# A change to a kernel

A Trainium2 kernel in raw Bass. Each change is traced through the code before it is run; then its result is given, and at the end why.

## The inputs

From the reference program:

~~~python
kernel_name = 'mk_perceiver_d1_seqx_r4_9be328'
~~~

The reference program's inputs, by name, type and shape:

~~~text
x: float32 [16, 64, 256]
ctx_1024: float32 [16, 1601, 256]
L0_xattn_Wq: float32 [256, 256]
L0_xattn_bq: float32 [256]
L0_xattn_Wk: float32 [256, 256]
L0_xattn_bk: float32 [256]
L0_xattn_Wv: float32 [256, 256]
L0_xattn_bv: float32 [256]
L0_xattn_Wo: float32 [256, 256]
L0_xattn_bo: float32 [256]
L0_attn_Wqkv: float32 [256, 768]
L0_attn_bqkv: float32 [768]
L0_attn_Wout: float32 [256, 256]
L0_attn_bout: float32 [256]
L0_ffn_wg: float32 [256, 8]
L0_ffn_W: float32 [8, 256, 256]
L0_ffn_b: float32 [8, 256]
~~~

## The kernel

This version passes the check below. Parts that the changes do not touch are left out, as marked.

~~~python
import numpy as np
import concourse.bass as bass
from concourse import mybir
from contextlib import ExitStack
P = 128
D = 256
KT = D // P
HEADS = 16
DH = D // HEADS
B = 16
SQ = 64
SK = 1601
NCH = -(-SK // P)
SKP = SK + SK % 2
LAST = SK - (NCH - 1) * P
HP = HEADS // 2
TILES = B * SQ // P
E = 8
CAP = B * SQ // E
EPS = 1e-5
VW = 66
OW = 65
NPAR = 4
NSB = 2
FRONTS, LANES = 3, 2
LAST_SLOT_FRONT = 5
SPOT_BATCH = 4
BY_SLOT = 5
SLOT_PARTS = 6
GROUPS = ((0, 3), (3, 5), (5, 6), (6, 7), (7, 8))
SLOTS = E * CAP
SEL = 72
C_ID, C_TRI, C_MASK, C_J, C_DESC, C_ROPE = 0, 128, 256, 264, 266, 274
NCONST = C_ROPE + 2 * DH
NPIECE = -(-SK // 512)
KUNITS = KT * NPIECE
VUNITS = -(-NCH // 2)
NREAL = KUNITS + VUNITS
# ... lines 39 to 45 stand in the diff
    if b == 0:
        return FIRST_ORDER
    return EVEN_ORDER if b % 2 == 0 and b < B - 2 else ODD_ORDER
KV_BASE = [sum(len(kv_order(a)) for a in range(b)) for b in range(B + 1)]
KV_AT = {(b, u): KV_BASE[b] + n for b in range(B) for n, u in enumerate(kv_order(b))}
KV_BANK = {x: (n if n < KV_BASE[1] else n - KV_BASE[1]) % (4 if n < KV_BASE[1] else 2) for x, n in KV_AT.items()}
KV_BEFORE = {x: max((n for y, n in KV_AT.items() if n < KV_AT[x] and KV_BANK[y] == KV_BANK[x]), default=-1) for x in KV_AT}
FIRST_V = next(u for u in ODD_ORDER if u >= KUNITS)
def act_frees(b, u):
    return u in (NREAL, NREAL + 2) or (b == 0 and KUNITS <= u < NREAL)
HIGHS = [x for x in KV_AT if x[1] < NREAL and not act_frees(*x)]
HIGH_AT = {x: n for n, x in enumerate(HIGHS)}
FREE_AT = {x: sum(act_frees(*y) == act_frees(*x) for y, m in KV_AT.items() if m <= n) for x, n in KV_AT.items()}
SHIFT_POS = [25, NM - 1]
PE_PROGRAM = [
    ("KKKKKKKKKKKKKmmKmmKmKmKmmKmKmKmmKmKmmmKKmmKmKmmKmKmmKKmmKmKmmsKmsmsKmsmsKmwsmswmwsKsmswmwwmKmsswmKwm"
     "wssmKsmswmwswmsmKsmsmwwsmswmwsmsKmwmsswmKmwwwswswwwswsKmmsswwmKsmswwKmssmKwwmssmwwmKmmsKmmswKmmssKwm"
     "swsmwwmswsKmsmwKmsKmsswmwmKmsswwKmwwwmKwsmKsKmswsmwwsmsKmmssKwmwsmswwmKswmwmwwssKmsmKmwswmmsKmsswwmm"
     "sKsmmswwwsKmKmsswmwmKswmmKmswKswwwmwKswKswwsmmKsmmsKmsmsKwmwwswwmsmKsKwsmKssmKswswmmKmmwwssmKswmmwKm"
     "swwswmswmwwssmKwswmmsKmmwKmKwwmwwswKsKssKsKssmwmKmwsmswwmsmKmwswwmwsmKswmsKmwssmwmKmsmKwsmsmwwwssmKm"
     "wmsswwKmssKmmKmsmwwKmmwwwwKwwsmKsKssKmswsmKmswswmmKmsKsmwwmsKKmmsKswsmmwwswsmwmsKmKmswmKswswmmwsKwms"
     "wwsmwKsmmKsmmsKmmwwwwKwswmwKsswKssmKmssmwKsmwwmssmwKswmmwswsmwKswwsmmKmmKssKmmwwsswwmwmKwmsKsmwwmssK"
     "msmKmmsKmwwmKwmswwKmwsKssKsmsmwKwmssmKswsKwmmswwwmswmKsmsKmsswwwmmswsKmwmKmKmsmKwwsmswwmKswswmmsKmss"
     "wmKmmsKmmwwKwwwsmwKsswKswsmKsmmsKsmwswwwmsmsKmKwmswmwwsmswwKmssmKmwswsmKswmwmKmmswKmsKmmsswwmwsmsKms"
     "mKmmwwwKwwswmwKsswKssmmKmwssmKswmswwmsKsmKswwmmsswwKwsmwsKwwmsmKwmssmKsmmKmwmsKwwsmsmwKwmmssKmKmmKmm"
     "wwwsKwmswKswsKwswKmmssKwssmwwwsmwswmsmKmswwsmKsmwKsmmKmKwmswmsmKmswmwsmsKwwmwmKmssmKmssmKwwmmwwssKww"
     "wmKswmKssKsmmwswsKmssmwwmwsswmKmssmKwmwwwsswmwKsKsmsmKsmKsmmKmmwwwKmsswmwwwKwsmsmKmssmKmsmKmmwwwKwww"
     "msKssKswwsKmsmsKmwsmKmwsmwsmwwwKsmmsKmwsmswwwmsmKsswmmKmswsmwKmswwmsmsKsmKsmmwKsmsKmKwwwmwwmwKmwswKs"
     "wsmwmsKsmsKssmKmwmwwsmwwsKswmmswsKmwsmswwmKswmsmwsKmmKmsswwmwsKmmswKmwmKsswmKswwswmKmwKmmKswmKssmmws"
     "wwsmsKmsmsKwmmwsswmwwmswKwsmKmsmKmswsmmKmssmwwmwsmwswmsmKmwswsmwmsKmsmwswmsZmwswwsAwswwwwssOswsAwsww"
     "ssOswswwswswsswwswssswwsHsswwsJHswwsTJAVOTSVwwwwwSPPwHwwWJVAP2PTOoWSA2HOoJPPhVTHlWVJS2AToOhSPPhlWPl2"
     "PHAocWOJAV2OHToJhSHhlTlVJcVPTPSWSPP2Wo2PPoxhWlxghcxglx2gcogFhFlFFFFcFFFFFF", 1),
]
ACT_PROGRAM = [
    ("KKgKKKKKKKKKKKKKKgKKKKKKKKKKKKRKKReKeeeeKeKeeKeeKeeeeeeKKeeeeeeKeeReeKReeeKeKeeKeeKeeKeKeeKeKeeeegeK"
     "eKeeeKeKKeeRKRKeeeeKeeKeeKeKeeeKeeeKeeKeeKeeeKKeeKReKeKRKeeeKeKeeeKeKeeKKeeeKeKeeKeeKeeeegeeKeKeRKKR"
     "KeeKeeKeKeeKeeeeKeKeeKeeeKeeKeeKeeeKKeeKKRKeRKeeKeKeeKeeKeKKeKeeKeeeeeKKeeegeKeKeeeKeKRKeRKeeeKeeeKe"
     "KeeeKeeKeeKKeeeKeKeeKeKeKeeKKeRKReKeeeKeeKeKeeeKeKeeKeeKeeKeKeegeKeeKeeKeKRKeReKeeKeeKeKeeeKeeeKeKee"
     "KeKeKeeKeKeeeKeeKRKeRKeeKeeeKeeeKeKeeKeeKeeKeeKKeeKeegeKKeeKKReKeRKeeeKKeeKeeeeeKeKeKeKeKeeeKKeeKeee"
     "KeKeeKRKReeKeeKeeKeeeeeKeeKKeeKeKeKKeeegeKeeKeKKReKeReKeeKeeKeeKeeKeeeKeeKeeKeKeeKeeeKKeeKKeKReRKeee"
     "KeKeeeKKeeeeKeeeeKeKKeeeKeeKeKeKeKKeKReeRKeeeKeeKeeKeeKeKeeeKeKeeeeeZKeeeKeReeReeeAeeeeeAeeeeeeeeeee"
     "eeHeeeHeeBATVTBVEEPPHEEVA2PTPBAH2EEPfPHViBTV2ABTEEfPPifEEPi2PAHlAV2HBTffHiTiBElVEVPTPBEEPP2EE2PPxhfi"
# ... lines 88 to 94 stand in the diff
     "mmKmKKKmKvmKmmKmmmmKmKkmmmKmKmammKmKmmKmmKmmmmKmKKKvmmKmmKmKmmKzmmmKamKmmmKmmKmmKjmmKKmmmKmmKmKKKKvm"
     "KmmmKmmmKKmmmKmmKmmKmmmmKKmmmKmmmaKmKKmKKmmvmmKKmmmmKmKmaKmmmKmmKmKmjmmKmKmmmKmmKmKKKKvmKmamKmmmmKmm"
     "KmmKmmmKmmmKmKmmKmmmKmKmKKmKmKmKmvmKmmmKKmmmmmaKmmKmKmmmKmKmKmmmKKmmKmKmKmmKvmmKmmKmKmmmmKmmmKmmmmmm"
     "KmKmmmKmaZpvppppXDXGDNpGLpNTLppTpXDGMMUUNaMMULUWvTXDxGWdNMgMLUUnXDGTNxLadgWTnMMUxUdXgDMnMUGUWN1xL3WX"
# ... lines 99 to 105 stand in the diff
]
def program(parts):
    return "".join(letters * times for letters, times in parts)
def max_unit(m):
    half, nth = divmod(m, 4 * FULL + 1)
    if nth < 4 * FULL:
        return [(0, 4 * half + nth // FULL, nth % FULL)]
    rest = SK - FULL * 512
    return [(j * rest, 4 * half + j, FULL) for j in range(4)]
def q_at(hp):
    return 2 * (hp % 4) + hp // 4
def front_pos(m):
    return m + (m >= SHIFT_POS[0])
FRONT = [m for m in range(MUNITS)]
FRONT.insert(SHIFT_POS[0], MUNITS)
FRONT.append(MUNITS + 1)
BATCHES = range(B)
GPS_CHUNKS, LAST_GPS = list(range(NCH)), [3, 6, 9]
GPS_LOW = [(b, k) for b in BATCHES for k in range(NCH) if k in (GPS_CHUNKS if b < B - 1 else LAST_GPS)]
DVE_LOW = [(b, k) for b in BATCHES for k in range(NCH) if (b, k) not in GPS_LOW]
GPS_COUNT = {unit: n + 1 for n, unit in enumerate(GPS_LOW)}
DVE_COUNT = {unit: n + 1 for n, unit in enumerate(DVE_LOW)}
SPLIT = 801
def piece(n):
    return n * 512, min(512, SK - n * 512)
def keys_of(k):
    return k * P, (P if k < NCH - 1 else LAST)
ONES2 = float(np.array([0x3F803F80], np.uint32).view(np.float32)[0])
def wait(eng, sem, value):
    if value > 0:
        eng.wait_ge(sem, value)
def low_quarters(u):
    n0, nn = piece(u % NPIECE) if u < KUNITS else (2 * (u - KUNITS) * P, min(2 * P, SK - 2 * (u - KUNITS) * P))
    return 2 if n0 + nn <= SPLIT else 4
def build(nc, x, ctxT, wqT, wkT, wvT, bqk, woT, wqkv, wout, brows, wg, weT, be, consts, ones2, out):
    f32, bf16 = mybir.dt.float32, mybir.dt.bfloat16
    ALU, ACT, AX = mybir.AluOpType, mybir.ActivationFunctionType, mybir.AxisListType
    ctx = ExitStack()
    with ctx:
        def sb(name, shape, dt=f32):
            return ctx.enter_context(nc.sbuf_tensor(name, shape, dt))
        def sem(name):
            return ctx.enter_context(nc.semaphore(name))
        cst = sb("cst", [P, NCONST])
        ident, tri = cst[:, C_ID:C_ID + P], cst[:, C_TRI:C_TRI + P]
        mask8, jmask = cst[:, C_MASK:C_MASK + 8], cst[:, C_J:C_J + 2]
        desc, rope = cst[:, C_DESC:C_DESC + E], cst[:, C_ROPE:C_ROPE + 2 * DH]
        ident_bf = sb("ident_bf", [P, P], bf16)
        ones_bf, tri_bf = sb("ones_bf", [P, P], bf16), sb("tri_bf", [P, P], bf16)
        half_neg = sb("half_neg", [P, TILES])
        x_all = sb("x_all", [P, TILES * D])
        att_all = sb("att_all", [P, TILES * D])
        cbuf = [sb(f"cbuf{p}", [P, KT, SK]) for p in range(2)]
        clow = [sb(f"clow{p}", [P, KT, SKP], bf16) for p in range(2)]
        khigh = sb("khigh", [P, KT, SKP], bf16)
        klow = sb("klow", [P, KT, SKP], bf16)
        kstack = [sb(f"kstack{p}", [P, HP, SKP], bf16) for p in range(2)]
        vstack = [sb(f"vstack{p}", [P, NCH, HP, VW], bf16) for p in range(2)]
        qstack = [sb(f"qstack{p}", [P, HP, P], bf16) for p in range(2)]
        prob = [sb(f"prob{p}", [P, HP * P]) for p in range(NPAR)]
        plow = [sb(f"plow{p}", [P, HP * P], bf16) for p in range(NPAR)]
        maxes = sb("maxes", [P, HP, NPIECE])
        mwords = sb("mwords", [P, 96 + 3 * HP])
        mcell = mwords[:, 96:].rearrange("p (h c) -> p h c", c=3)
        mhalves = mcell.rearrange("p h c -> p (h c)").bitcast(bf16).rearrange("p (h c) -> p h c", c=6)
        mparts = [mwords[:, 3 * hp + 1:3 * hp + 99].bitcast(bf16)[:, 1::2] for hp in range(HP)]
        oparts = sb("oparts", [P, 2, 4, 64])
        orec = sb("orec", [P, 2, 4])
        w_f = [att_all[:, n * KT * D:(n + 1) * KT * D].rearrange("p (k n) -> p k n", k=KT) for n in range(2)]
        w_hi = [sb(f"w_hi{n}", [P, KT, D], bf16) for n in range(2)]
        w_lo = [sb(f"w_lo{n}", [P, KT, D], bf16) for n in range(2)]
        bcol = sb("bcol", [P, 2, KT])
        bvcol = sb("bvcol", [P, 2, KT])
        bq4 = sb("bq4", [P, KT])
        wq_sb = sb("wq_sb", [P, KT, D])
        h0 = sb("h0", [P, D])
        h0T = sb("h0T", [P, KT, P])
        qbd = [sb(f"qbd{n}", [P, 2 * KT, P], bf16) for n in range(2)]
        q_dram = nc.dram_tensor("q_blocks", [2, B, P, KT * P], bf16, kind="Internal").ap()
        st0 = sb("st0", [P, 6])
# ... lines 186 to 217 left out
        f_T = [carve(D, keys_rooms) for _ in lanes]
        f_x, f_rows = [carve(D, keys_rooms) for _ in lanes], [carve(D, keys_rooms) for _ in lanes]
        f_high, f_low = ([carve(D // 2, keys_rooms) for _ in lanes] for _ in range(2))
        dense = range(TILES - BY_SLOT)
        b_high, b_low = ([carve(D // 2) for _ in dense] for _ in range(2))
        sc, kbd_flat = ([carve(4 * D) for _ in lanes] for _ in range(2))
        vbd = [carve(2 * HP * 2 * (DH + 1)).rearrange("p (b h j d) -> p b h j d", b=2, h=HP, j=2) for _ in fronts]
        sqT = [carve(D) for _ in lanes]
        a2, res, h2 = ([carve(D) for _ in lanes] for _ in range(3))
        y = [carve(D) for _ in dense]
# ... lines 228 to 235 left out
        b_T = [carve_late(D) for _ in lanes]
# ... lines 237 to 248 left out
        group_of = lambda t: next(g for g, (a, b) in enumerate(GROUPS) if a <= t < b)
        x2_kept = [carve_late(D) for _ in range(BY_SLOT)] + [carve_late(D, 4) for _ in dense]
        back = [kbd_flat[2][:, n * D:(n + 1) * D] for n in range(4)] + [sc[2][:, 1, n * D:(n + 1) * D] for n in range(2)]
        slot_rows = [carve_late(2 * D, 1) for _ in range(E // 2)]
        s_high, s_low = ([carve_late(D, 1).bitcast(bf16).rearrange("p (n c) -> p n c", c=P) for _ in lanes] for _ in range(2))
# ... lines 254 to 256 left out
        zeros = att_all[:, (TILES - 1) * D:TILES * D]
        x2_of = lambda t: x2_kept[t]
        def lane_tiles(name, shape):
            return [sb(f"{name}_{n}", shape) for n in lanes]
        smax, srec = (lane_tiles(n, [P, HEADS]) + [carve_late(HEADS)] for n in ("smax", "srec"))
        stats, mv, ve, rs = ({a: lane_tiles(n + a, shape) for a in "12"} for n, shape in
                             (("stats", [P, 6]), ("mv", [P, 2]), ("ve", [P, 1]), ("rs", [P, 1])))
        for rows, n in ((stats, 6), (mv, 2), (ve, 1), (rs, 1)):
            rows["1"].append(carve_late(n))
        lg, ex, eq, keep, spare_row = (carve_late(TILES * E, 3).rearrange("p (t e) -> p t e", e=E) for _ in range(5))
        wgt = carve_late(len(dense) * E, 3).rearrange("p (t e) -> p t e", e=E)
        mask = sb("mask", [P, TILES, E], bf16)
        spot = sb("spot", [P, 1 + BY_SLOT])
        slot = carve_late(TILES).bitcast(mybir.dt.int32)
        kept, total, spare, weight, lmax, lsum, first, gate = (carve_late(TILES, 3) for _ in range(8))
        by_tile = lambda rows, a, b: rows[:, a:b].unsqueeze(2).to_broadcast([P, b - a, E])
        desc_of = lambda a, b: desc.unsqueeze(1).to_broadcast([P, b - a, E])
        ps_kv = ctx.enter_context(nc.psum_tensor("ps_kv", [P, 2, 512], f32))
        ps_front = ctx.enter_context(nc.psum_tensor("ps_front", [P, 2, 512], f32))
        ps_score = ctx.enter_context(nc.psum_tensor("ps_score", [P, NSB, 512], f32))
        ps_out = ctx.enter_context(nc.psum_tensor("ps_out", [P, 2, 512], f32))
        f_bank = [[pair[:, n, :] for n in range(2)] for pair in (ps_kv, ps_front, ps_score)]
        b_bank = [[ps_out[:, n, r * D:(r + 1) * D] for r in range(2)] for n in lanes]
        ld_ones, ld_ones2, qbd_hi_rdy, q_rdy = (sem(n) for n in ("ld_ones", "ld_ones2", "qbd_hi_rdy", "q_rdy"))
        ld_x, ld_x2, ld_c, ld_wk, ld_wv, ld_wq, ld_b, ld_t, ld_o, ld_row, ld_e = (
            sem("ld_" + n) for n in ("x", "x2", "c", "wk", "wv", "wq", "b", "t", "o", "row", "e"))
        ones_set, st0_rdy, mv0_rdy, var0_rdy, rs0_rdy, bq4_rdy = (
            sem(n) for n in ("ones_set", "st0_rdy", "mv0_rdy", "var0_rdy", "rs0_rdy", "bq4_rdy"))
        fills_set = sem("fills_set")
        h0_rdy, q_sent, w_rdy, c_first, kv_free_act, v0_rdy, v0_low = (
            sem(n) for n in ("h0_rdy", "q_sent", "w_rdy", "c_first", "kv_free_act", "v0_rdy", "v0_low"))
        c_loaded = [sem("c_loaded0"), sem("c_loaded1")]
        q_loaded = sem("q_loaded")
        k_stacked = [sem(f"k_stacked{hp}") for hp in range(HP)]
        clow_done = sem("clow_done")
        wk_high, clow_dve = sem("wk_high"), sem("clow_dve")
        kv_done, kv_free, high_done = sem("kv_done"), sem("kv_free"), sem("high_done")
        m_done, m_free = sem("m_done"), sem("m_free")
        max_done, shift_ready, shift_done, shift_copied = (
            sem(n) for n in ("max_done", "shift_ready", "shift_done", "shift_copied"))
        score_done, exp_done, pv_done = sem("score_done"), sem("exp_done"), sem("pv_done")
        plow_dve, plow_gps = sem("plow_dve"), sem("plow_gps")
        out_inverse, out_read, att_done = sem("out_inverse"), sem("out_read"), sem("att_done")
        ev = {n: sem("t_" + n) for n in (
            "bvrow", "c_ps", "crow", "xb", "attT_ps", "attT", "o_ps", "x1", "stats1", "agg1", "var1", "rs1", "res",
            "h1", "h1T_ps", "h1H", "h1L", "qk_ps", "v_ps", "v", "rot", "rT_ps", "qT", "kbd", "s_ps", "smax", "sub", "exp",
            "pT_ps", "pT", "pv_ps", "srec", "att2", "att2T_ps", "att2T", "w_ps", "x2", "stats2", "agg2", "var2", "rs2",
            "h2", "h2T_ps", "h2T", "h2H", "h2L", "lg_ps", "lg", "lmax", "lsub", "ranked", "first", "mask", "lsum", "ex",
            "gate", "loc_ps", "keep", "wgt", "e_ps", "y", "slot_part", "slot", "spot",
            "sT_ps", "sH", "sL", "s_ps2", "sy", "back")}
        out_sent = sem("t_out")
        zeros_set, zeros_sent, y_sent = (sem("t_" + n) for n in ("zeros", "zeros_sent", "y_sent"))
        scattered = [sem(f"t_scattered{n}") for n in lanes]
        x_loaded = [sem(f"t_x_loaded{n}") for n in range(E // 2)]
        gathered = [sem(f"t_gathered{n}") for n in range(BY_SLOT)]
        mask_rdy = sem("t_mask4")
        ld_be, picked_rdy, pick_rdy, bias_rdy, wrot_rdy, we_rdy, vbd_set = (
            sem("t_" + n) for n in ("ld_be", "picked", "pick", "bias", "wrot", "we", "vbd"))
        locations = lambda a, b: b_bank[(b - 1) % LANES][1][:, 0:(b - a) * E].rearrange("p (t e) -> p t e", e=E)
        block = ctx.enter_context(nc.Block())
        def high(a):
            return a.bitcast(bf16)[:, 1::2]
        def kv_bank(b, u):
            return (ps_kv, ps_out)[KV_BANK[b, u] // 2][:, KV_BANK[b, u] % 2, :]
        def wait_free(eng, units):
            for frees, done in ((False, kv_free), (True, kv_free_act)):
                wait(eng, done, max((FREE_AT[x] for x in units if act_frees(*x) == frees), default=0))
        def bank_users(b, u):
            return [x for x, n in KV_AT.items() if n == KV_BEFORE[b, u]]
        def v0_stage(u):
            return prob[(u - KUNITS) // 2][:, (u - KUNITS) % 2 * 512:(u - KUNITS) % 2 * 512 + 512]
        def query_unit(t, u):
            return (0, u) if t == 0 else (2 * (t - 1), u + 2)
        def query_tile(b, u):
            return b // 2 + (u - NREAL) // 2
        def c_high(par, k, n0, n):
            return cbuf[par][:, k, :].bitcast(bf16)[:, 2 * n0 + 1:2 * (n0 + n):2]
        def p_high(slot, c0, n):
            return prob[slot][:, :].bitcast(bf16)[:, 2 * c0 + 1:2 * (c0 + n):2]
        @block.sync
        def _(sp):
            for n0, n1 in ((0, SPLIT), (SPLIT, SK)):
                sp.dma_start(cbuf[0][:, :, n0:n1], ctxT[0].rearrange("(k p) n -> p k n", p=P)[:, :, n0:n1])\
                    .then_inc(c_loaded[0] if n0 else c_first, 16)
                if n0 == 0:
# ... lines 342 to 349 stand in the diff
            def send_queries(t):
                wait_free(sp, [query_unit(t, NREAL + 1)])
# ... lines 352 to 370 stand in the diff
                    wait(sp, kv_done, KV_BASE[b + 1])
                    sp.dma_start(cbuf[par][:, :, :], ctxT[b + 2].rearrange("(k p) n -> p k n", p=P))\
                        .then_inc(c_loaded[par], 16)
            send_queries(0)
            for b in BATCHES:
                keys(b)
                if 1 <= b <= E + BY_SLOT:
                    sp.wait_ge(zeros_set, 1)
                    empty = slot_x[(b - 1) * P:b * P, :] if b <= E else slot_y[SLOTS + (b - 1 - E) * P:SLOTS + (b - E) * P, :]
                    sp.dma_start(empty, zeros).then_inc(zeros_sent, 16)
                if b == B - 2:
                    sp.wait_ge(kv_done, KV_BASE[B - 1])
                    sp.dma_start(wo_sb, woT.rearrange("(k p) n -> p k n", p=P)).then_inc(ld_o, 16)
                    sp.dma_start(wout_sb, wout.rearrange("(k p) n -> p k n", p=P)).then_inc(ld_o, 16)
                    sp.dma_start(brow[:, 0, :], brows[D:2 * D].partition_broadcast(P)).then_inc(ld_row, 16)
                    sp.dma_start(brow[:, 1, :], brows[5 * D:6 * D].partition_broadcast(P)).then_inc(ld_row, 16)
            sp.wait_ge(kv_done, KV_BASE[B])
            for k in range(KT):
                sp.dma_start(we_sb[k].rearrange("p (e n) -> p e n", e=E),
                             weT.rearrange("e (k p) n -> k p e n", p=P)[k]).then_inc(ld_e, 16)
            for n in lanes:
                sp.wait_ge(scattered[n], 16 * len(range(n, BY_SLOT, LANES)))
            for p in range(E // 2):
                sp.dma_start(slot_rows[p].rearrange("p (e d) -> p e d", e=2),
                             slot_x[pair_rows(p), :].rearrange("(e p) d -> p e d", p=P))\
                    .then_inc(x_loaded[p], 16)
            for p in range(E // 2):
                sp.wait_ge(ev["sy"], p + 1)
                sp.dma_start(slot_y[pair_rows(p), :].rearrange("(e p) d -> p e d", p=P),
                             slot_rows[p].rearrange("p (e d) -> p e d", e=2)).then_inc(y_sent, 16)
            for t in range(BY_SLOT):
                sp.wait_ge(ev["back"], t + 1)
                sp.dma_start(out[t * P:t * P + P, :], back[t]).then_inc(out_sent, 16)
            for t in range(BY_SLOT, TILES):
                sp.wait_ge(ev["y"], E * (t - BY_SLOT + 1))
                sp.dma_start(out[t * P:t * P + P, :], y[t - BY_SLOT]).then_inc(out_sent, 16)
            sp.wait_ge(out_sent, 16 * TILES)
        @block.gpsimd
        def _(pool):
            nc.gpsimd.memset(ones_bf[:, :], 1.0).then_inc(ones_set, 1)
            nc.gpsimd.memset(bias3[:, :], 0.0).then_inc(ones_set, 1)
            nc.gpsimd.memset(half_neg[:, :], -0.5).then_inc(ones_set, 1)
            nc.gpsimd.memset(zeros, 0.0).then_inc(zeros_set, 1)
            pool.wait_ge(ones_set, 3)
            def query_norm(t):
                pool.wait_ge(var0_rdy, t + 1)
                nc.gpsimd.tensor_tensor(rs0[:, :], ve0[:, :], half_neg[:, 0:1], ALU.pow).then_inc(rs0_rdy, 1)
                pool.wait_ge(rs0_rdy, t + 1)
                if t:
                    pool.wait_ge(kv_done, KV_AT[query_unit(t - 1, NREAL)] + 1)
                nc.gpsimd.tensor_scalar(h0[:, :], x_all[:, t * D:(t + 1) * D], mv0[:, 0:1], rs0[:, :],
                                        ALU.subtract, ALU.mult).then_inc(h0_rdy, 1)
            query_norm(0)
            def low_context(b, quarter):
                par, k, (a, n) = b % 2, quarter % 2, ((0, SPLIT), (SPLIT, SK - SPLIT))[quarter // 2]
                if quarter == 0 and b >= 2:
                    pool.wait_ge(kv_done, KV_BASE[b - 1])
                if b == 0 and quarter < 2:
                    pool.wait_ge(c_first, 16)
                else:
                    pool.wait_ge(c_loaded[par], 16 * (b // 2 + 1))
                nc.gpsimd.tensor_tensor(clow[par][:, k, a:a + n], cbuf[par][:, k, a:a + n], c_high(par, k, a, n),
                                        ALU.subtract).then_inc(clow_done, 1)
            for quarter in range(3):
                low_context(0, quarter)
            for r in range(3):
                pool.dma_start(bias3[32 * r:32 * r + E, 2 * D:3 * D], be).then_inc(ld_be, 16)
                pool.dma_start(bias3[32 * r:32 * r + 1, 0:2 * D],
                               brows[2 * D:4 * D].rearrange("(p n) -> p n", p=1)).then_inc(ld_be, 16)
            pool.dma_start(bvcol[:, 0, :], brows[0:D].rearrange("(k p) -> p k", p=P),
                           allow_slow_non_contiguous=True).then_inc(ld_be, 16)
            pool.dma_start(bvcol[:, 1, :], brows[4 * D:5 * D].rearrange("(k p) -> p k", p=P),
                           allow_slow_non_contiguous=True).then_inc(ld_be, 16)
            pool.dma_start(wqkv_sb[:, :, :], wqkv.rearrange("(k p) n -> p k n", p=P)).then_inc(ld_t, 16)
            pool.dma_start(wg_sb[:, :, :], wg.rearrange("(k p) n -> p k n", p=P)).then_inc(ld_t, 16)
            def rotated(dst, src):
                nc.gpsimd.tensor_tensor(dst[..., 0:8], src[..., 0:8], src[..., 1:DH:2], ALU.subtract).then_inc(wrot_rdy, 1)
                nc.gpsimd.tensor_tensor(dst[..., 8:DH], src[..., 8:DH], src[..., 0:DH:2], ALU.add).then_inc(wrot_rdy, 1)
            def fold(n, contexts_done, values_done, chunks_done, norms_done):
                pool.wait_ge(clow_done, contexts_done)
# ... lines 451 to 477 left out
            def low_prob(b, k):
                _, n = keys_of(k)
# ... lines 480 to 506 left out
                        pool.wait_ge(vbd_set, FRONTS + 2 * n + j + 1)
            def first_constant(t):
                pool.wait_ge(ev["crow"], 1)
                x_rows = x_all[:, t * D:(t + 1) * D]
                nc.gpsimd.tensor_tensor(x_rows, x_rows, crow[:, 0, :], ALU.add).then_inc(ev["xb"], 1)
            def second_constant(t):
                n = t % FRONTS
                pool.wait_ge(ev["crow"], 2)
                pool.wait_ge(ev["x1"], t + 1)
                if t == 0:
                    pool.wait_ge(score_done, 2 * NCH * (B - 1))
                    pool.wait_ge(pv_done, NCH * (B - 1))
                wait(pool, ev["x2"], t + 1 - FRONTS)
                nc.gpsimd.tensor_tensor(res[n], f_x[n], crow[:, 1, :], ALU.add).then_inc(ev["res"], 1)
            def inverse_root(t, a):
                n = lane(t, a)
                pool.wait_ge(ev["var" + a], t + 1)
                nc.gpsimd.tensor_tensor(rs[a][n][:, :], ve[a][n][:, :], half_neg[:, 0:1], ALU.pow).then_inc(ev["rs" + a], 1)
            def low_rows(t):
                n = t % LANES
                pool.wait_ge(ev["h2T"], t + 1)
                pool.wait_ge(ev["h2H"], t - BY_SLOT + 1)
                d = t - BY_SLOT
                nc.gpsimd.tensor_tensor(flat3(b_low[d]), flat3(b_T[n]), flat3(b_high[d]), ALU.subtract).then_inc(ev["h2L"], 1)
            def rows_to_slots(t):
                if t == 0:
                    pool.wait_ge(zeros_sent, 16 * (E + BY_SLOT))
                pool.wait_ge(ev["h2"], t + 1)
                pool.wait_ge(ev["slot"], group_of(t) + 1)
                pool.indirect_dma_start(slot_x, bass.IndirectOffsetOnAxis(ap=slot[:, t:t + 1], axis=0), h2_kept[t], None)\
                    .then_inc(scattered[t % LANES], 16)
            def rows_back(t):
                if t == 0:
                    pool.wait_ge(zeros_sent, 16 * (E + BY_SLOT))
                    pool.wait_ge(y_sent, 16 * (E // 2))
                pool.indirect_dma_start(back[t], None, slot_y, bass.IndirectOffsetOnAxis(ap=slot[:, t:t + 1], axis=0))\
                    .then_inc(gathered[t], 16)
            def low_experts(quarter):
                k, a = quarter // 2, quarter % 2 * 4 * D
                pool.wait_ge(ld_e, 32)
                w = we_sb[k][:, a:a + 4 * D]
                nc.gpsimd.tensor_tensor(we_low[k][:, a:a + 4 * D], w, high(w), ALU.subtract).then_inc(we_rdy, 1)
            contexts = iter([(b, quarter) for b in BATCHES[1:] for quarter in range(4)])
            chunks, folds, roots = iter(GPS_LOW), iter(range(3 + KT)), iter(range(1, TILES))
            contexts_done, values_done, chunks_done, norms_done, values = 3, 0, 0, 1, iter(range(KUNITS, NREAL))
            tiles = {kind: iter(range(TILES)) for kind in "btrRI"}
            tiles.update(Y=iter(range(BY_SLOT, TILES)), s=iter(range(BY_SLOT)), g=iter(range(BY_SLOT)))
            for letter in program(POOL_PROGRAM):
                if letter == "c":
                    low_context(*next(contexts))
                    contexts_done += 1
                if letter == "f":
                    fold(next(folds), contexts_done, values_done, chunks_done, norms_done)
                if letter == "v":
                    first_values_low(next(values))
                    values_done += 1
                if letter == "q":
                    query_norm(next(roots))
                    norms_done += 1
                if letter == "p":
                    chunks_done += 1
                if letter == "p":
                    low_prob(*next(chunks))
                if letter == "Z":
                    rooms_empty()
                if letter == "b":
                    first_constant(next(tiles["b"]))
                if letter == "t":
                    second_constant(next(tiles["t"]))
                if letter == "r":
                    inverse_root(next(tiles["r"]), "1")
                if letter == "R":
                    inverse_root(next(tiles["R"]), "2")
                if letter == "Y":
                    low_rows(next(tiles["Y"]))
                if letter == "I":
                    low_experts(next(tiles["I"]))
                if letter == "s":
                    rows_to_slots(next(tiles["s"]))
                if letter == "g":
# ... lines 587 to 592 stand in the diff
                if t == 0:
                    pe.wait_ge(ld_c, 16)
                wait_free(pe, bank_users(b, u))
                for k in range(KT):
                    mm = nc.tensor.transpose(kv_bank(b, u)[:, k * P:(k + 1) * P], h0[:, k * P:(k + 1) * P], ident)
# ... lines 598 to 603 stand in the diff
                    for k in range(KT):
                        mm = nc.tensor.matmul(kv_bank(b, u)[:, 0:2 * KT * SQ]
                                              .rearrange("p (b o q) -> p b o q", b=2, o=KT)[:, :, o, :],
                                              wq_sb[:, k, o * P:(o + 1) * P],
                                              h0T[:, k, :].rearrange("p (b q) -> p b q", b=2),
                                              start=(k == 0), stop=(k == KT - 1), skip_group_check=True)
                mm.then_inc(kv_done, 1)
            def project(b, u):
                par = b % 2
                if b == 0:
                    pe.wait_ge(c_first, 16)
                if b or low_quarters(u) == 4:
                    pe.wait_ge(c_loaded[par], 16 * (b // 2 + 1))
                if low_quarters(u) == 2:
                    pe.wait_ge(clow_done, 4 * b - (b > 0) + 2)
                else:
                    pe.wait_ge(clow_done, 4 * b + 3)
                    pe.wait_ge(clow_dve, 1)
                if b == 0:
                    pe.wait_ge(w_rdy, 1 if u < KUNITS else 3)
                wait_free(pe, bank_users(b, u))
                ps = kv_bank(b, u)
                if u < KUNITS:
                    t, n = divmod(u, NPIECE)
                    n0, nn = piece(n)
                    terms = [(w, c, k) for k in range(KT) for w, c in ((w_hi, 0), (w_hi, 1), (w_lo, 0))]
                    for j, (w, c, k) in enumerate(terms):
                        rhs = clow[par][:, k, n0:n0 + nn] if c else c_high(par, k, n0, nn)
                        mm = nc.tensor.matmul(ps[:, 0:nn], w[0][:, k, t * P:(t + 1) * P], rhs,
                                              start=(j == 0), stop=(j == len(terms) - 1))
                else:
                    c0 = 2 * (u - KUNITS)
                    for a, c in enumerate(range(c0, min(c0 + 2, NCH))):
                        n0, nn = keys_of(c)
                        terms = [(w, hi, k) for k in range(KT) for w, hi in ((w_hi, 1), (w_lo, 1), (w_hi, 0))]
                        for j, (w, hi, k) in enumerate(terms):
                            lhs = c_high(par, k, n0, nn) if hi else clow[par][:, k, n0:n0 + nn]
                            mm = nc.tensor.matmul(ps[0:nn, a * D:(a + 1) * D], lhs, w[1][:, k, :],
                                                  start=(j == 0), stop=(j == len(terms) - 1))
                mm.then_inc(kv_done, 1)
            def bank_free(b, pos):
                b, pos = (b, pos - 2) if pos >= 2 else (b - 1, pos - 2 + NM)
                if pos in SHIFT_POS:
                    wait(pe, shift_copied, 2 * b + SHIFT_POS.index(pos) + 1)
                else:
                    wait(pe, m_free, MUNITS * b + pos - (pos > SHIFT_POS[0]) + 1)
            def max_scores(b, m):
                par = b % 2
                ps = ps_front[:, front_pos(m) % 2, :]
                bank_free(b, front_pos(m))
                if m == 0:
                    pe.wait_ge(q_loaded, 48 * (b + 1))
                for at, hp, n in max_unit(m):
                    n0, nn = piece(n)
                    if n == 0:
                        pe.wait_ge(k_stacked[hp], 48 * (b + 1))
                    mm = nc.tensor.matmul(ps[:, at:at + nn], qstack[par][0:96, q_at(hp), :],
                                          kstack[par][0:96, hp, n0:n0 + nn], start=True, stop=True)
                mm.then_inc(m_done, 1)
            def shift_rows(b, half):
                pe.wait_ge(shift_ready, 2 * b + half + 1)
                bank_free(b, SHIFT_POS[half])
                for j in range(4):
                    mm = nc.tensor.matmul(ps_front[0:98, SHIFT_POS[half] % 2, j * P:(j + 1) * P],
                                          mparts[4 * half + j], ident_bf[:, :], start=True, stop=True)
                mm.then_inc(shift_done, 1)
            def score_half(b, h):
                k, e = divmod(h, 2)
                n0, nn = keys_of(k)
                par = b % 2
                wait(pe, exp_done, 2 * NCH * b + h - NSB + 1)
                if k == 0:
                    pe.wait_ge(shift_copied, 2 * b + e + 1)
                if h == 0 and b == 0:
                    pe.wait_ge(fills_set, 3)
                    pe.wait_ge(ld_ones, 16)
                if h == 0 and b == 1:
                    pe.wait_ge(ld_ones2, 16)
                for j in range(4):
                    hp = 4 * e + j
                    mm = nc.tensor.matmul(ps_score[0:nn, h % NSB, j * P:(j + 1) * P],
                                          kstack[par][0:98, hp, n0:n0 + nn], qstack[par][0:98, q_at(hp), :],
                                          start=True, stop=True)
                mm.then_inc(score_done, 1)
            def weigh(b, k, half):
                par = b % 2
                n0, nn = keys_of(k)
                slot = (NCH * b + k) % NPAR
                if half == 0:
# ... lines 693 to 696 left out
                    if k == 0:
                        if b == 0:
                            wait_free(pe, [(0, u) for u in FIRST_ORDER])
                            pe.wait_ge(v0_low, VUNITS)
                        wait(pe, out_read, b)
                for part in range(2):
                    for hp in range(4 * half, 4 * half + 4):
                        o = ps_out[:, half, (hp % 4) * OW:(hp % 4 + 1) * OW]
                        lhs = plow[slot][0:nn, hp * P:(hp + 1) * P] if part else p_high(slot, hp * P, P)[0:nn]
                        mm = nc.tensor.matmul(o[:, 32 * part:OW], lhs, vstack[par][0:nn, k, hp, 32 * part:OW],
# ... lines 707 to 719 left out
            def product3(dst, rows_high, rows_low, w_high, w_low, biases=()):
                terms = [(rows, w, k) for k in range(KT)
                         for rows, w in ((rows_high, w_high), (rows_high, w_low), (rows_low, w_high))]
                for i, (rows, w, k) in enumerate(terms):
                    mm = nc.tensor.matmul(dst, rows[:, k, :], w(k), start=(i == 0), stop=(i == len(terms) - 1 and not biases),
                                          skip_group_check=True)
                for i, (cols, row, bias) in enumerate(biases):
# ... lines 727 to 729 left out
            def constants():
# ... lines 731 to 734 left out
                for a, w in enumerate((wo_sb, wout_sb)):
# ... lines 736 to 804 left out
            def self_columns(t):
# ... lines 806 to 810 left out
                for g, (a, b) in enumerate(GROUPS):
# ... lines 812 to 830 left out
            def counts(g):
                a, b = GROUPS[g]
                pe.wait_ge(ones_set, 3)
                pe.wait_ge(ev["mask"], g + 1)
                nc.tensor.matmul(locations(a, b), tri_bf[:, :], mask[:, a:b, :], start=True, stop=(b == 1), skip_group_check=True)
                for t in range(a, b):
                    for s in range(t):
                        mm = nc.tensor.matmul(locations(a, b)[:, t - a, :], ones_bf[:, :], mask[:, s, :], start=False,
# ... lines 839 to 877 left out
            tiles = {kind: iter(range(TILES)) for kind in "AOHJVTSW2ohl"}
            groups = iter(range(len(GROUPS)))
            halves = iter([(t, r) for t in range(TILES) for r in range(2)])
            pairs = iter([(t, pair) for t in range(BY_SLOT, TILES) for pair in range(E // 2)])
            columns, products = iter(range(E // 2)), iter(range(E // 2))
            for letter in program(PE_PROGRAM):
                if letter == "x":
                    slot_columns(next(columns))
                if letter == "g":
                    slot_experts(next(products))
# ... lines 888 to 938 left out
        def _(act):
            act.dma_start(x_all[:, 0:D], x[0:P, :]).then_inc(ld_x, 16)
# ... lines 941 to 956 left out
            def query_high(t):
                act.wait_ge(q_rdy, t + 1)
                wait(act, q_sent, 32 * t)
# ... lines 960 to 965 left out
            def high_part(b, u):
                par = b % 2
# ... lines 968 to 978 left out
                else:
# ... lines 980 to 984 left out
                    nc.scalar.copy(vstack[par][0:rows, c0:c0 + nch, :, 32:64],
                                   kv_bank(b, u)[0:rows, 0:nch * D].rearrange("p (c h d) -> p c h d", c=nch, h=HP))\
                        .then_inc(high_done, 1)
            def exponentials(b, h):
                k, e = divmod(h, 2)
                _, nn = keys_of(k)
# ... lines 991 to 997 left out
                nc.scalar.activation(prob[slot][0:nn, e * 512:e * 512 + 512], ps_score[0:nn, h % NSB, :], ACT.Exp)\
                    .then_inc(exp_done, 1)
            def copy_shift(b, half):
                act.wait_ge(shift_done, 2 * b + half + 1)
                nc.scalar.copy(qstack[b % 2][96:98, half::2, :],
# ... lines 1003 to 1060 left out
            query_tiles = iter(range(TILES))
            tiles = {kind: iter(range(TILES)) for kind in "AHVTB2fi"}
            groups = iter(range(len(GROUPS)))
            tiles.update(h=iter(range(BY_SLOT, TILES)), x=iter(range(E // 2)), y=iter(range(E // 2)))
            exps, copies = (iter([(t, r) for t in range(TILES) for r in range(2)]) for _ in range(2))
# ... lines 1066 to 1118 left out
        def _(dve):
# ... lines 1120 to 1122 left out
            def query_moments(t):
                if t < 2:
                    dve.wait_ge(ld_x2 if t else ld_x, 16)
                wait(dve, mv0_rdy, t)
                nc.vector.bn_stats(st0[:, :], x_all[:, t * D:(t + 1) * D]).then_inc(st0_rdy, 1)
# ... lines 1128 to 1161 left out
            def query_low(t):
# ... lines 1163 to 1165 left out
                wait(dve, q_sent, 32 * t)
# ... lines 1167 to 1188 left out
            def low_prob(b, k):
                _, nn = keys_of(k)
# ... lines 1191 to 1196 left out
            def low_part(b, u):
                par = b % 2
# ... lines 1199 to 1207 left out
                else:
# ... lines 1209 to 1211 left out
                    v = vstack[par][0:rows, c0:c0 + nch, :, :]
# ... lines 1213 to 1215 left out
            def maximum(b, m):
# ... lines 1217 to 1219 left out
                _, hp, n = unit[0]
                _, nn = piece(n)
# ... lines 1222 to 1259 left out
            def first_sum(t):
# ... lines 1261 to 1264 left out
                nc.vector.tensor_tensor(f_x[n], f_bank[n][1][:, 0:D], x_all[:, t * D:(t + 1) * D], ALU.add)\
# ... lines 1266 to 1393 left out
            queries = {kind: iter(range(kind != "j", TILES)) for kind in "kzj"}
            maxima = iter([(b, m) for b in BATCHES for m in range(MUNITS)])
            chunks, quotients, rows_of = iter(DVE_LOW), iter(BATCHES), iter(BATCHES)
            tiles = {kind: iter(range(TILES)) for kind in "XDGNLTWxdgn"}
            routed, weighed = iter(range(len(GROUPS))), iter(range(len(GROUPS)))
            tops, parts = (iter([(t, r) for t in range(TILES) for r in range(2)]) for _ in range(2))
            pairs = iter([(t, pair) for t in range(BY_SLOT, TILES) for pair in range(E // 2)])
# ... lines 1401 to 1438 left out
                    t = next(tiles["D"])
# ... lines 1440 to 1515 left out
~~~

## The check

Each version is built for the chip and then run in the instruction-level simulator with its race detector on. The run must end, and the outputs must be finite and agree with the reference within bounds. A version can fail by a data race, a semaphore race, a deadlock, NaN or inf, wrong values, a read of memory that it has not written, or a refusal by the build. The simulator fills memory that was never written with NaN and refuses most reads of bytes that still belong to an earlier tile. The race detector takes semaphore waits and drains, with what follows from them, as order. Queue order serves between TensorE's matmuls and transposes, except in the row-tile case below; on another engine it does not order a compute instruction's write after an earlier compute instruction's read, whatever the distance. It also counts as data races, when nothing orders them, two engines on one PSUM bank and 32-partition quadrant, reads included; two matmuls from different row tiles of one tiling mode into one bank and quadrant; and two Pool instructions in which different Q7 cores both read or both write the same 16 partitions, the cores being counted from each operand's start partition. A wait on an engine's compute instruction covers its earlier compute instructions. Most reads of SBUF or PSUM bytes last written under another tensor's name are refused, padding included.

## Change 1, to the kernel above

~~~diff
--- before.py
+++ after.py
@@ -39,7 +39,7 @@
 FULL = SK // 512
 MUNITS = 2 * (4 * FULL + 1)
 NM = MUNITS + 2
-FIRST_ORDER = [15, 16, 0, 1, 2, 3, 4, 5, 17, 6, 8, 9, 10, 11, 12, 7, 13, 18, 14]
+FIRST_ORDER = [15, 16, 0, 1, 2, 3, 4, 5, 6, 7, 8, 9, 10, 11, 12, 17, 13, 18, 14]
 EVEN_ORDER = [0, 1, 2, 3, 4, 5, 6, 8, 9, 17, 7, 10, 11, 12, 13, 18, 14]
 ODD_ORDER = [0, 1, 2, 3, 4, 5, 6, 8, 9, 7, 10, 11, 12, 13, 14]
 def kv_order(b):
@@ -88,7 +88,7 @@
      "xylhfxyixl2yyfhil", 1),
 ]
 DVE_PROGRAM = [
-    ("jKKKkKBzKkzKKCKmmmmmkmKmmjmmKmKmmKmKzmmKmKmmKmKmmKKmmKmKmKmKmmKmmmKmKmmmmKmKmmmmmKmmKmmmmmKmmKvKmmKm"
+    ("jKKKKBKKKCKKmkzmmmkzmmkmmjmmKmKmmKmKzmmKmKmmKmKmmKKmmKmKmKmKmmKmmmKmKmmmmKmKmmmmmKmmKmmmmmKmmKvKmmKm"
      "mkmKmmKmmmmKmKmmmKmjmmKKmmKmmammKmKKmKKmmmKvmKmmmmKKmmmmKmmKmmmmKmKmKmmKmmmKmKKaKmmKmmKvmmKmKmmKmzKm"
      "KmmmmKmammkjmmKmmKmKmmKmKKKvKKmmKmmmKmmmKKmmmKmmmmKmammKmmKmKmmKmmKmKKvKKmKmmmKmmKmmKzkmmaKmmmKmmKmK"
      "mjmmKmKmmmKmmKmKKKvmKmamKmKmmmmmKKmmmKmKmmmmKmKmKmmmKmmKmKKmKKmmKmvKmKmmmKmmzmmmKmKmmKmmjKmmKmKammmK"
@@ -99,7 +99,7 @@
      "DdGTNgXDLGxdngNTnMMLU1UT3MMUUWMMUUWxdgnxdqg1nqWq31qxd3gnyyyy1yyffy3fyyffyyy", 1),
 ]
 POOL_PROGRAM = [
-    ("qcvccvvfqcfvvcvcvfccppppppppppppppppppccppcpcppppcpqppppfcpppcppcppppccpcppfpcpppppppppcppppppcppcpc"
+    ("cvccvvqfqcfvvcvcvfccppppppppppppppppppccppcpcppppcpqppppfcpppcppcppppccpcppfpcpppppppppcppppppcppcpc"
      "ppppqcpppcpppccpppppppcpppppcpcppcpppppqcppppppccppcpppppccppppppcpppcppppqcppppppppppcccpppppppppcc"
      "pcpcppppqpppppppcppcpccppppcpppcppcpppcpppppcppppppppccpcpppppppppppppppppbbpprrtZbptrbIbtbIIbrRrRbt"
      "tRrrRtrsRsIsttssRRYYRggggYg", 1),
@@ -342,8 +342,6 @@
                     sp.dma_start(w_f[0][:, :, :], wkT.rearrange("(k p) n -> p k n", p=P)).then_inc(ld_wk, 16)
                 else:
                     sp.dma_start(w_f[1][:, :, :], wvT.rearrange("(k p) n -> p k n", p=P)).then_inc(ld_wv, 16)
-            sp.dma_start(x_all[:, D:TILES * D].rearrange("p (t d) -> p t d", t=TILES - 1),
-                         x.rearrange("(t p) d -> p t d", p=P)[:, 1:TILES, :]).then_inc(ld_x2, 16)
             sp.dma_start(cbuf[1][:, :, :], ctxT[1].rearrange("(k p) n -> p k n", p=P)).then_inc(c_loaded[1], 16)
             sp.dma_start(kstack[0][96:98, :, :].rearrange("p a n -> p (a n)").bitcast(f32), ones2).then_inc(ld_ones, 16)
             sp.dma_start(kstack[1][96:98, :, :].rearrange("p a n -> p (a n)").bitcast(f32), ones2).then_inc(ld_ones2, 16)
@@ -352,19 +350,27 @@
                 for n in range(2):
                     sp.dma_start(q_dram[n, 2 * t:2 * t + 2].rearrange("b p n -> p b n"),
                                  qbd[n][:, :, :].rearrange("p (b o) c -> p b (o c)", o=KT)).then_inc(q_sent, 16)
+            def load_queries(b):
+                sp.wait_ge(q_sent, 32 * (b // 2 + 1))
+                for g, n in enumerate((0, 0, 1)):
+                    sp.dma_start(qstack[b % 2][32 * g:32 * g + 32, :, :].rearrange("p (r o) c -> p r (o c)", o=KT),
+                                 q_dram[n, b].rearrange("(r p) n -> p r n", p=32)).then_inc(q_loaded, 16)
             def keys(b):
                 par = b % 2
                 wait(sp, score_done, 2 * NCH * (b - 1))
-                sp.wait_ge(q_sent, 32 * (b // 2 + 1))
-                for g, n in enumerate((0, 0, 1)):
-                    sp.dma_start(qstack[par][32 * g:32 * g + 32, :, :].rearrange("p (r o) c -> p r (o c)", o=KT),
-                                 q_dram[n, b].rearrange("(r p) n -> p r n", p=32)).then_inc(q_loaded, 16)
+                if b:
+                    load_queries(b)
                 for t in range(KT):
                     wait_free(sp, [(b, u) for u in range(NPIECE * t, NPIECE * (t + 1))])
                     for r in range(4):
                         for g, src in enumerate((khigh, klow, khigh)):
                             sp.dma_start(kstack[par][32 * g:32 * g + 32, 4 * t + r, 0:SK],
                                          src[32 * r:32 * r + 32, t, 0:SK]).then_inc(k_stacked[4 * t + r], 16)
+                        if b == 0 and t == 0 and r == 0:
+                            load_queries(0)
+                    if b == 0 and t == 0:
+                        sp.dma_start(x_all[:, D:TILES * D].rearrange("p (t d) -> p t d", t=TILES - 1),
+                                     x.rearrange("(t p) d -> p t d", p=P)[:, 1:TILES, :]).then_inc(ld_x2, 16)
                 if b % 2 == 0 and b < B - 2:
                     send_queries(b // 2 + 1)
                 if b + 2 < B:
@@ -587,6 +593,11 @@
                     rows_back(next(tiles["g"]))
         @block.tensor
         def _(pe):
+            def warm(products):
+                for _ in range(products):
+                    nc.tensor.matmul(ps_score[:, 0, 0:P], ones_bf[:, :], ones_bf[:, :], start=True, stop=True)
+            pe.wait_ge(ones_set, 1)
+            warm(40)
             def norm_columns0(b, u):
                 t = query_tile(b, u)
                 pe.wait_ge(h0_rdy, t + 1)
@@ -598,6 +609,7 @@
                 mm.then_inc(kv_done, 1)
             def query(b, u):
                 if query_tile(b, u) == 0:
+                    warm(12)
                     pe.wait_ge(ld_wq, 16)
                 wait_free(pe, [(b, u - 1)] + bank_users(b, u))
                 for o in range(KT):
~~~

### Trace

1. The diff, in order.
 - `FIRST_ORDER`: unit 7 moves forward, unit 17 moves back. This touches `KV_AT`, `KV_BANK`, `KV_BEFORE`, `FREE_AT`, `HIGH_AT`.
 - `DVE_PROGRAM`: the first letters are reordered.
 - `POOL_PROGRAM`: the first `q` moves after `cvccvv`.
 - Sync prologue: the `x_all` tail load (`ld_x2`) is removed.
 - `load_queries` is split out. For b = 0 it is issued after the first stack of t = 0, and the `x_all` load follows t = 0.
 - Tensor: `warm(40)` after `ones_set` 1, and `warm(12)` in `query` for tile 0; both write `ps_score` bank 0, columns 0:128.

2. Constants. SK = 1601 gives NCH = 13, FULL = 3, NPIECE = 4, KUNITS = 8, VUNITS = 7, NREAL = 15, MUNITS = 26. The new order has 19 entries, each of 0 to 18 once: 15, 16 at 0, 1; units 0–7 at 2–9; 8–12 at 10–14; then 17, 13, 18, 14 at 15–18. `KV_BASE[1]` stays 19, so later batches keep their places. Banks go mod 4: 17 takes bank 3 (before it index 11, unit 9), 18 takes bank 1 (index 13, unit 11), 14 takes bank 2 (index 14, unit 12).

3. Do the free counts still match their increments? `FREE_AT` is recomputed from `KV_AT`. ScalarE frees 15, 8–12, 17, 13, 14; VectorE frees 16, 0–7, 18. Each count holds if the engine takes units in KV order. The K iterators are left out, but the letters fit: ACT `KKg` then fourteen `K` then `g` gives 15, 0, then 1–7, 8–12, 17, 13, and `g` (query_high of tile 1) just before 14. The old order puts the same unit 13 before that `g`.

4. VectorE letters. Old prefix `jKKKkKBzKkzKKCKmmmmmkmKmmj`, new `jKKKKBKKKCKKmkzmmmkzmmkmmj`: both hold nine K, eight m, three k, two z, B, C and two j. Nine K fit 16 and 0–7; unit 18 then comes as the tenth, after ten m. In the old code the ninth K, after six m, fits unit 7 at index 15, which TensorE issued after five m.

5. Could the ninth K before the first m hang? TensorE starts with 13 K: indices 0–12, units 15, 16, 0–10. Unit 7 is at index 9, ahead of any m. Index 9 needs the bank of index 5 (unit 3) only. Values wait for `w_rdy` 3; if B and C feed it, both come by the seventh K, and unit 7 itself waits only for `w_rdy` 1. This start does not stall.

6. Could moments of tile 1 now hang, since k comes after the first m? m 0 needs `q_loaded` 48 and `k_stacked[0]` 48. SP issues `send_queries(0)` after unit 16 is freed, then waits for units 0–3, then the r = 0 stacks and `load_queries(0)`. None of it needs tile 1. The `x_all` load follows t = 0 without another wait, so `dve.wait_ge(ld_x2 ...)` ends. `query_norm(1)` has no `ld_x2` wait of its own, but waits `var0_rdy` 2, which follows the moments.

7. Pool: `cvccvvq`. The three v are values 8, 9, 10, at indices 10–12, inside the first 13 K, and ScalarE reaches them before 17. So q(1) is reached. It waits for `kv_done` of (0,15), index 0. Counts at the first `f` are unchanged: three contexts, three values, two norms. Then q(2) waits for (0,17) at index 15, issued after five m; VectorE has k, z for tile 2 after four m. The hidden reuse waits on `mv0` would need h0 of tile 1, already given. k of tile 3 after six m may need q(2), hence 17, which TensorE issues after m 4. No circle appears.

8. Middle of batch 0 on TensorE: K14@2 m (11), K15@4 (12), K16@5 (17), K17@6 (13), K18@8 (18), K19@9 (14), K20@10, being (1,0). VectorE does eight m, then j for tile 1, which matches unit 18 after eight m. ScalarE stands at `g` until then, but has freed 13 and 17, so 18 and 14 have their banks; (1,0) takes bank 0 behind index 16 (unit 13), freed before `g`. (1,1) takes bank 1 behind 18, freed by the tenth K. This part runs through.

9. Does the earlier unit 7 let batch 1's queries satisfy batch 0's `q_loaded` wait? Units 4–7 no longer hold SP until after m 0. But keys(0) still ends with `send_queries(1)`, which waits for unit 18, and `sp.wait_ge(kv_done, ...)` with 19; both follow m 0 on TensorE. So `load_queries(1)` is issued after the 48 was consumed. For `q_sent`, 32 at b = 0 can only come from tile 0's two DMAs, since `send_queries(1)` is issued later. `k_stacked[7]`: m 22 waits for 48, and (1,7) is K29 after 24 m; batch 1's stack cannot come before that wait.

10. `load_queries(0)` bytes: `qstack[0]` rows 0–95, three groups of 32, 16 × 3 = 48. Rows 96–98 belong to `copy_shift`. `q_dram` is read after `q_sent`. For b ≥ 1 the score wait still stands before the call. Legal shapes are those of the old lines.

11. Warm matmuls: operands `ones_bf` [128,128] bf16, output fp32 128 columns, inside one bank. `ones_bf` is written by Pool's first memset, with `ones_set` 1. Could another memset meet that wait? All three increments come from Pool in issue order, and the wait covers the first. The Trainium skill says matmuls start and complete in program order, so the later `score_half` write into bank 0 follows; its 98 rows also need the full row tile, and `start=True` overwrites. ScalarE reads only after `score_done`. The two-engine collision that the skill's PSUM page describes would need another early user of `ps_score`; the printed lines give it to scores and the late front only. `warm(12)` leaves `mm` to the projection loop.

12. Values: the arithmetic is unchanged; only order moves. The riskiest new piece is unit 17's later place with k after the first m; the closing facts are that m 0 needs only units 0–3 and tile 0, and that 17's bank follows unit 9. Hidden iterators and hidden moment waits leave some doubt. The forecast is that it runs and agrees.

Verdict before the run: it passes the check (chance of passing: 82 in 100).

### Result

The version passed the check.

## Why change 1 passed

A near version deadlocked:

~~~text
DeadlockException: Deadlock detected!
simulate(): machine quiescent with 18 timeline(s) still parked — deadlock:
  Core 0: DVE waits for SP, SP waits for DVE.
  Core 0: DVE is stuck at I-14753 (EventSemaphore, just before kernel.py:1139): ld_x2 (Sem105) is 0 and must be >= 16. SP I-79 (DMACopy, kernel.py:372) would add 16, but comes 15 instructions after I-63, where SP is stuck.
  Core 0: SP is stuck at I-63 (DMACopy, kernel.py:367): kv_free (Sem144) is 3 and must be >= 5. DVE I-14756 (TensorScalarPtr, kernel.py:1218) would add 1, but comes 2 instructions after I-14753, where DVE is stuck; 237 more instructions would add to it.
[cut]
~~~

From that version to this one:

~~~diff
--- before.py
+++ after.py
@@ -40,5 +40,5 @@
 MUNITS = 2 * (4 * FULL + 1)
 NM = MUNITS + 2
-FIRST_ORDER = [15, 16, 0, 1, 2, 3, 4, 5, 6, 8, 9, 10, 17, 11, 12, 7, 13, 18, 14]
+FIRST_ORDER = [15, 16, 0, 1, 2, 3, 4, 5, 6, 7, 8, 9, 10, 11, 12, 17, 13, 18, 14]
 EVEN_ORDER = [0, 1, 2, 3, 4, 5, 6, 8, 9, 17, 7, 10, 11, 12, 13, 18, 14]
 ODD_ORDER = [0, 1, 2, 3, 4, 5, 6, 8, 9, 7, 10, 11, 12, 13, 14]
@@ -89,5 +89,5 @@
 ]
 DVE_PROGRAM = [
-    ("jKKKkKBzKkzKKCKmmmmmkmKmmjmmKmKmmKmKzmmKmKmmKmKmmKKmmKmKmKmKmmKmmmKmKmmmmKmKmmmmmKmmKmmmmmKmmKvKmmKm"
+    ("jKKKKBKKKCKKmkzmmmkzmmkmmjmmKmKmmKmKzmmKmKmmKmKmmKKmmKmKmKmKmmKmmmKmKmmmmKmKmmmmmKmmKmmmmmKmmKvKmmKm"
      "mkmKmmKmmmmKmKmmmKmjmmKKmmKmmammKmKKmKKmmmKvmKmmmmKKmmmmKmmKmmmmKmKmKmmKmmmKmKKaKmmKmmKvmmKmKmmKmzKm"
      "KmmmmKmammkjmmKmmKmKmmKmKKKvKKmmKmmmKmmmKKmmmKmmmmKmammKmmKmKmmKmmKmKKvKKmKmmmKmmKmmKzkmmaKmmmKmmKmK"
@@ -100,5 +100,5 @@
 ]
 POOL_PROGRAM = [
-    ("qcvccvvfqcfvvcvcvfccppppppppppppppppppccppcpcppppcpqppppfcpppcppcppppccpcppfpcpppppppppcppppppcppcpc"
+    ("cvccvvqfqcfvvcvcvfccppppppppppppppppppccppcpcppppcpqppppfcpppcppcppppccpcppfpcpppppppppcppppppcppcpc"
      "ppppqcpppcpppccpppppppcpppppcpcppcpppppqcppppppccppcpppppccppppppcpppcppppqcppppppppppcccpppppppppcc"
      "pcpcppppqpppppppcppcpccppppcpppcppcpppcpppppcppppppppccpcpppppppppppppppppbbpprrtZbptrbIbtbIIbrRrRbt"
~~~

The place most easily broken is the moved `x_all` tail load. `keys(0)` now issues it only after `wait_free` on units 0–3 and the t = 0 stacks, while `k` for tile 1 waits on it through `dve.wait_ge(ld_x2 if t else ld_x, 16)`. Units 0–3 need five VectorE frees: 16, 0, 1, 2, 3.

The near version began `jKKKkK`: three frees, then `k`. Its message shows exactly that: `kv_free` 3, SP needs 5, the next free sits behind `ld_x2`, and SP's load sits behind the free.

The passing `jKKKKBKKKCKKmk` places nine K before the first `k`, so SP gets its five. One m also stands before that `k`, and `FIRST_ORDER` keeps this safe. TensorE issues thirteen K before m 0, and unit 17 waits `h0_rdy` 2, hence tile 1. The near order had 17 at index 12, inside those thirteen; the new `DVE_PROGRAM` with it would close another circle (not run). At index 15, unit 17 follows five m. m 0 itself needs `q_loaded` and `k_stacked[0]`, whose DMAs SP issues ahead of the `x_all` load.

The rule, from code and message: an in-order queue must not wait for a load whose issuer, ahead of that load, waits for that queue's later letters.

On a chip. No chip run of this version is shown, and a pass in the simulator leaves that open.

The trace in hindsight. The forecast was right. Steps 4 to 7 decided it: nine K precede the first `k`, m 0 needs nothing of tile 1, and unit 17 is issued after five m.

Step 7, "three contexts": `contexts_done` starts at 3 and is 6 at the first `f`. Step 8, "freed 13 and 17, so 18 and 14 have their banks": by `KV_BEFORE` they follow units 11 and 12; 17 matters to 18 only through `query`'s `(b, u - 1)`, and 13 gates (1,0). Step 10, "Rows 96–98": `96:98` is rows 96 and 97. Step 1 lists `HIGH_AT` as touched, but in batch 0 it counts only units 0–7, which keep their order, so its values do not change.

Step 5's `B` and `C`, step 7's hidden reuse waits and step 11's other early users of `ps_score` rested on left-out lines. The pass settles these doubts for the simulator.

To carry over. When a load is moved behind waits on another queue's releases, count the releases that queue makes before it first waits for the load, and check that no work placed before that wait needs the loaded data.
